# A change to a kernel

A Trainium2 kernel in raw Bass. Each change is traced through the code before it is run; then its result is given, and at the end why.

## The inputs

From the reference program:

~~~python
kernel_name = 'mk_gnn_ffn_d1_gnn_r8_f16b9f'
~~~

The reference program's inputs, by name, type and shape:

~~~text
x: float32 [6250, 256]
src: int32 [100000]
dst: int32 [100000]
edge_weight1: float32 [100000, 1]
L0_gnn_W_src: float32 [256, 256]
L0_gnn_W_dst: float32 [256, 256]
L0_gnn_att_src: float32 [4, 64]
L0_gnn_att_dst: float32 [4, 64]
L0_gnn_bias: float32 [256]
L0_gnn_ln_gamma: float32 [256]
L0_gnn_ln_beta: float32 [256]
L0_gnn_prelu_w: float32 [256]
L0_ffn_Wg: float32 [256, 8]
L0_ffn_bg: float32 [8]
L0_ffn_bias: float32 [8]
L0_ffn_W1: float32 [8, 256, 512]
L0_ffn_b1: float32 [8, 512]
L0_ffn_W2: float32 [8, 512, 256]
L0_ffn_b2: float32 [8, 256]
~~~

## The kernel

This version passes the check below. Parts that the changes do not touch are left out, as marked.

~~~python
import numpy as np
import concourse.bass as bass
from concourse import mybir
from contextlib import ExitStack
F32 = mybir.dt.float32
F32R = mybir.dt.float32r
I32 = mybir.dt.int32
I16 = mybir.dt.int16
BF16 = mybir.dt.bfloat16
ALU = mybir.AluOpType
ACT = mybir.ActivationFunctionType
AX = mybir.AxisListType
P = 128
N, D = 6250, 256
E = 100000
HEADS, HC = 4, 64
NEG_SLOPE, LN_EPS = 0.2, 1e-5
TILES = -(-N // P)
NP_ = TILES * P
PAD_NODE = NP_ - 1
CH = 7
CHUNKS = TILES // CH
ET = 8
SUP = ET * P
NSUP = -(-E // SUP)
EP = NSUP * SUP
ROW = D + HEADS
KD = D // P
NX, HID = 8, 512
KH = HID // P
GT = 4
GROUPS = TILES // GT
YB = 2
PARTS = 3
SLOTS = 4
TINY = 1e-30
assert TILES % CH == 0 and NSUP % SLOTS == 2 and TILES - GROUPS * GT == 1
def hold(engine, semaphore, value, passed):
    engine.wait_ge(semaphore, value)
    engine.sem_inc(passed, 1)
def build_program(nc, x, src_idx, dst_part, dst_row, W_src, W_dst, att_src, att_dst, bias, ln_gamma, ln_beta,
                  prelu_w, Wg, bg, gbias, W1, b1, W2, b2, out):
    x_tiles = x.rearrange("(t p) d -> p t d", p=P)
    out_tiles = out.rearrange("(t p) d -> p t d", p=P)
    table = nc.dram_tensor("h_src_table", [NP_, ROW], F32).ap()
    table_tiles = table.rearrange("(t p) c -> p t c", p=P)
    bounds_dram = nc.dram_tensor("bounds_dram", [NSUP, 2], I32).ap()
    dst16 = nc.dram_tensor("dst16", [NSUP, SUP], I16).ap()
    sums_dram = nc.dram_tensor("sums_dram", [NP_, ROW], F32).ap()
    sums_tiles = sums_dram.rearrange("(t p) c -> p t c", p=P)
    whole = ExitStack()
    with whole:
        def sb(name, shape, dt=F32, ctx=whole):
            return ctx.enter_context(nc.sbuf_tensor(name, shape, dt))
        def ps(name, shape, ctx):
            return ctx.enter_context(nc.psum_tensor(name, shape, F32))
        def sem(name):
            return whole.enter_context(nc.semaphore(name))
        ident = sb("ident", [P, P])
# ... lines 60 to 62 left out
        sp_passed, dve_passed, pe_passed, pool_passed = sem("sp_passed"), sem("dve_passed"), sem("pe_passed"), sem("pool_passed")
        acc_ctx = ExitStack()
        with acc_ctx:
# ... lines 66 to 99 left out
                ps_h = ps("ps_h", [P, 2, 512], c)
# ... lines 101 to 109 left out
                def _(sp):
                    sp.dma_start(rows[:], dst_row).then_inc(rows_in, 16)
                    sp.dma_start(dst_i[:], dst_part).then_inc(dst_in, 16)
                    with sp.Fori(0, CHUNKS) as g:
                        sp.dma_start(xs[:, bass.ds(g * CH, CH), :], x_tiles[:, bass.ds(g * CH, CH), :]).then_inc(x_in, 16)
                        hold(sp, x_in, g * 16 + 16, sp_passed)
                    sp.wait_ge(rows16_ready, 1)
                    sp.dma_start(dst16, rows16[:]).then_inc(dst16_out, 16)
                    sp.wait_ge(dst16_out, 16)
                    hold(sp, lohi_ready, 1, sp_passed)
                    sp.dma_start(bounds_dram, lohi_i[:]).then_inc(bounds_in, 16)
                    hold(sp, bounds_in, 16, sp_passed)
                    sp.dma_start(bounds[:], bounds_dram[None, :, :]).then_inc(bounds_in, 16)
                    hold(sp, bounds_in, 32, sp_passed)
                    with sp.Fori(0, CHUNKS) as g:
                        hold(sp, h_out, g * CH + CH + 1, sp_passed)
                        sp.dma_start(table_tiles[:, bass.ds(g * CH, CH), :], hs[:, bass.ds(g * CH, CH), :]).then_inc(table_out, 16)
                    hold(sp, table_out, 16 * CHUNKS, sp_passed)
# ... lines 128 to 149 left out
                def _(pool):
                    nc.gpsimd.memset(ident[:], 0.0)
                    nc.gpsimd.memset(eps[:], LN_EPS)
                    nc.gpsimd.iota(node_id_i[:], pattern=[[P, TILES + 1]], base=0, channel_multiplier=1)
                    nc.gpsimd.iota(col_id_i[:], pattern=[[1, P]], base=0, channel_multiplier=0)
                    pool.drain()
                    nc.gpsimd.tensor_copy(node_id[:], node_id_i[:])
                    nc.gpsimd.tensor_copy(col_id[:], col_id_i[:])
                    nc.gpsimd.affine_select(out=ident[:], in_=ident[:], compare_op=ALU.not_equal, fill=1.0, base=0,
                                            pattern=[[-1, P]], channel_multiplier=1)
                    pool.drain()
                    nc.gpsimd.memset(gmax_all[:], 0.0).then_inc(consts, 1)
                    nc.gpsimd.memset(acc[:], 0.0)
                    pool.wait_ge(consts, 1)
                    pool.wait_ge(gmax_ready, 1)
                    nc.gpsimd.partition_all_reduce(gmax_all[:], gmax[:], P, bass.bass_isa.ReduceOp.max).then_inc(gmax_done, 1)
# ... lines 166 to 230 left out
                def _(pe):
                    pe.sem_inc(xT_done, CH)
                    pe.sem_inc(h_done, CH)
                    pe.wait_ge(consts, 1)
                    pe.wait_ge(w_ready, 1)
                    with pe.Fori(0, CHUNKS) as g:
                        for j in range(CH):
                            t = g * CH + j
                            pe.wait_ge(xn_ready, t + 1)
                            for k in range(KD):
                                i = nc.tensor.transpose(ps_T[:, j % 2, k * P:(k + 1) * P], xn[:, j, k * P:(k + 1) * P], ident[:])
                            i.then_inc(xT_done, 1)
                            pe.wait_ge(xT_ready, t + 1)
                            pe.wait_ge(h_out, t + 1 if j == 0 else t)
                            for k in range(KD):
                                i = nc.tensor.matmul(ps_h[:, j % 2, 0:D + 2 * HEADS], xnT[:, j, k, :], w_aug[:, k, :],
                                                     start=(k == 0), stop=(k == KD - 1))
                            i.then_inc(h_done, 1)
            with edge_ctx:
                with ExitStack() as c:
# ... lines 251 to 270 left out
                    HALF = ET // 2
                    TURNS = (NSUP - 2) // SLOTS
# ... lines 273 to 278 left out
                    def ahead(s, u, i, k):
                        return s + k, (u + k) % SLOTS, i + (u + k) // SLOTS
# ... lines 281 to 285 left out
                    def _(sp):
                        for u in range(SLOTS):
                            sp.dma_start(idx[:, u, :], src_idx[u]).then_inc(idx_in[u], 16)
                        for u in range(2):
                            sp.dma_start(row_b[:, u, :], dst16[u:u + 1, :].partition_broadcast(P)).then_inc(row_in[u], 16)
                        with sp.Fori(0, (NSUP - SLOTS - 2) // SLOTS) as i:
                            for u in range(SLOTS):
                                s = i * SLOTS + u
                                hold(sp, row_used, s + 1, sp_passed)
                                sp.dma_start(row_b[:, u % 2, :], dst16[bass.ds(s + 2, 1), :].partition_broadcast(P)).then_inc(row_in[u % 2], 16)
                                hold(sp, gathered[u], i * (16 * ET) + 16 * ET, sp_passed)
                                sp.dma_start(idx[:, u, :], src_idx[bass.ds(s + SLOTS, 1)].rearrange("a p r -> (a p) r")).then_inc(idx_in[u], 16)
                        for s in range(NSUP - SLOTS - 2, NSUP - 2):
                            sp.wait_ge(row_used, s + 1)
                            sp.dma_start(row_b[:, s % 2, :], dst16[s + 2:s + 3, :].partition_broadcast(P)).then_inc(row_in[s % 2], 16)
                            if s + SLOTS < NSUP:
                                sp.wait_ge(gathered[s % SLOTS], (s // SLOTS + 1) * 16 * ET)
                                sp.dma_start(idx[:, s % SLOTS, :], src_idx[s + SLOTS]).then_inc(idx_in[s % SLOTS], 16)
                    @block.gpsimd
                    def _(pool):
                        def step(s, u, i, behind):
                            pool.wait_ge(idx_in[u], i * 16 + 16)
                            hold(pool, msg_used, s + 1, pool_passed)
                            for r in range(ET):
                                nc.gpsimd.indirect_dma_start(
                                    out=msg[:, u, r, :], out_offset=None, in_=table,
                                    in_offset=bass.IndirectOffsetOnAxis(ap=idx[:, u, r:r + 1], axis=0)
                                ).then_inc(gathered[u], 16)
                        steps(pool, step)
                    @block.scalar
                    def _(act):
                        def weigh(s, u):
                            act.wait_ge(score_ready, s + 1)
                            nc.scalar.activation(msg[:, u, :, D:ROW], score[:, u % 2, :, :], ACT.Exp).then_inc(p_ready, 1)
                        def step(s, u, i, behind):
                            if behind == 2:
                                weigh(*ahead(s, u, i, 2)[:2])
                        weigh(0, 0)
                        weigh(1, 1)
                        steps(act, step)
# ... lines 326 to 426 left out
                    def _(pe):
# ... lines 428 to 434 left out
                        W = PARTS * 2 * HEADS
# ... lines 436 to 486 left out
                def _(sp):
                    sp.dma_start(sums_tiles, acc[:, 0:TILES, :]).then_inc(acc_out, 16)
                    sp.wait_ge(acc_out, 16)
        with ExitStack() as c:
# ... lines 491 to 499 left out
            b1T = sb("b1T", [P, NX * KH], F32, c)
            b2_sb = sb("b2_sb", [NX, D], F32, c)
            vec = sb("vec", [P, 4, D], F32, c)
            ramp_i = sb("ramp_i", [P, GT, NX], I32, c)
            ramp = sb("ramp", [P, GT, NX], F32, c)
            sums = sb("sums", [P, GT, ROW], F32, c)
            xg = sb("xg", [P, GT, D], F32, c)
            tmp = sb("tmp", [P, GT, D], F32, c)
            rden = sb("rden", [P, GT, HEADS], F32, c)
            y = sb("y", [P, 2 * GT, D], F32, c)
            xTh = sb("xTh", [P, 2 * KD, GT * P], F32R, c)
            xTl = sb("xTl", [P, 2 * KD, GT * P], F32R, c)
            h32 = sb("h32", [P, KH, GT * P], F32, c)
            hh = sb("hh", [P, KH, GT * P], F32R, c)
            hl = sb("hl", [P, KH, GT * P], F32R, c)
            stats = sb("stats3", [P, GT, 6], F32, c)
            meanvar = sb("meanvar3", [P, GT, 2], F32, c)
            sd = sb("sd3", [P, GT], F32, c)
            rstd = sb("rstd3", [P, GT], F32, c)
            nmr = sb("nmr3", [P, GT], F32, c)
            logitT = sb("logitT", [NX, GT * P], F32, c)
            logit = sb("logit", [P, GT, NX], F32, c)
            work = sb("work", [P, GT, NX], F32, c)
            pick = sb("pick", [P, 2, GT, NX], F32, c)
# ... lines 524 to 526 left out
            wts = sb("wts", [P, 2, GT], F32, c)
            comb_new = sb("comb_new", [P, GT, NX], F32, c)
            comb = sb("comb", [P, 2 * GT, NX], F32, c)
            combT = sb("combT", [NX, GT, P], F32, c)
            ps_h = ps("ps_h3", [P, KH, 512], c)
            ps_y = ps("ps_y3", [P, YB, 512], c)
            ps_p = ps("ps_p3", [P, 2, 512], c)
            raw = h32[:, :, :].rearrange("p (u k) n -> p u (k n)", u=2)
            small_in, raw_in, raw_used, raw_hi = sem("small_in"), [sem("raw_in0"), sem("raw_in1")], sem("raw_used"), sem("raw_hi")
            ramp_ready, b1T_done, b1T_ready, weights_ready = sem("ramp_ready"), sem("b1T_done"), sem("b1T_ready"), sem("weights_ready")
            sums_in, xg_in, y_out = sem("sums_in"), sem("xg_in"), sem("y_out")
            rden_ready, o_ready, affine_ready, pos_ready, x1_ready = (sem("rden_ready"), sem("o_ready"), sem("affine_ready"),
                                                                      sem("pos_ready"), sem("x1_ready"))
            stats_ready, sd_ready, rstd_ready, norm_ready = sem("stats3_ready"), sem("sd3_ready"), sem("rstd3_ready"), sem("norm3_ready")
# ... lines 541 to 546 left out
            HU = NX * KH
            block = c.enter_context(nc.Block())
            def all_groups(engine, run):
                with engine.Fori(0, GROUPS - 1) as g:
                    run(g, GT, GT, g * (NX * GT))
                run(GROUPS - 1, GT, 1, (GROUPS - 1) * NX * GT)
                run(GROUPS, 1, 0, GROUPS * NX * GT)
            def at(tensor, g, slots, j=0, n=1):
                first_row = (g % 2) * slots + j
                rows_ = tensor[:, bass.ds(first_row, n), :]
                return rows_
            @block.sync
            def _(sp):
                sp.dma_start(wg[:], Wg.rearrange("(k p) n -> p k n", p=P)).then_inc(small_in, 16)
                sp.dma_start(gate_b[:, 0, :], bg.partition_broadcast(P)).then_inc(small_in, 16)
                sp.dma_start(gate_b[:, 1, :], gbias.partition_broadcast(P)).then_inc(small_in, 16)
                sp.dma_start(b1_rows[:], b1.rearrange("e (k p) -> (e k) p", p=P)).then_inc(small_in, 16)
                sp.dma_start(b2_sb[:], b2).then_inc(small_in, 16)
                for k, v in enumerate((bias, ln_gamma, ln_beta, prelu_w)):
                    sp.dma_start(vec[:, k, :], v.partition_broadcast(P)).then_inc(small_in, 16)
                def load_sums(tile, tiles):
                    sp.dma_start(sums[:, 0:tiles, :], sums_tiles[:, bass.ds(tile, tiles), :]).then_inc(sums_in, 16)
                def load_x(tile, tiles):
                    sp.dma_start(xg[:, 0:tiles, :], x_tiles[:, bass.ds(tile, tiles), :]).then_inc(xg_in, 16)
                load_sums(0, GT)
                load_x(0, GT)
                with sp.Fori(0, NX) as e:
                    sp.wait_ge(raw_used, 2 * e + 1)
                    sp.dma_start(raw[:, 0, :].rearrange("p (k n) -> p k n", k=KD),
                                 W1[bass.ds(e, 1)].rearrange("a (k p) n -> p (a k) n", p=P)).then_inc(raw_in[0], 16)
                    sp.wait_ge(raw_used, 2 * e + 2)
                    sp.dma_start(raw[:, 1, :].rearrange("p (k n) -> p k n", k=KH),
                                 W2[bass.ds(e, 1)].rearrange("a (k p) n -> p (a k) n", p=P)).then_inc(raw_in[1], 16)
                def run(g, tiles, tiles_next, sums_before):
                    if tiles_next:
                        hold(sp, x1_ready, g + 1, sp_passed)
                        load_sums(g * GT + GT, tiles_next)
                        load_x(g * GT + GT, tiles_next)
                    hold(sp, y_added, sums_before + NX * tiles + YB, sp_passed)
                    sp.dma_start(out_tiles[:, bass.ds(g * GT, tiles), :], at(y, g, GT, 0, tiles)).then_inc(y_out, 16)
                all_groups(sp, run)
                sp.wait_ge(y_out, 16 * (GROUPS + 1) + 32)
            @block.gpsimd
            def _(pool):
                pool.sem_inc(y_out, 32)
                nc.gpsimd.iota(ramp_i[:], pattern=[[0, GT], [1, NX]], base=-NX, channel_multiplier=0)
                pool.drain()
                nc.gpsimd.tensor_copy(ramp[:], ramp_i[:]).then_inc(ramp_ready, 1)
                pool.wait_ge(small_in, 16 * 9)
                def prepare(g, tiles):
                    def row(k):
                        return vec[:, k, :].unsqueeze(1).to_broadcast([P, tiles, D])
                    o = sums[:, 0:tiles, 0:D]
                    pool.wait_ge(rden_ready, g + 1)
                    for j in range(tiles):
                        oj = sums[:, j, 0:D].rearrange("p (h c) -> p h c", h=HEADS)
                        nc.gpsimd.tensor_tensor(oj, oj, rden[:, j, :].unsqueeze(2).to_broadcast([P, HEADS, HC]), ALU.mult)
                    pool.drain()
                    nc.gpsimd.tensor_tensor(o, o, row(0), ALU.add).then_inc(o_ready, 1)
                    pool.wait_ge(norm_ready, 2 * g + 1)
                    nc.gpsimd.tensor_tensor(o, o, row(1), ALU.mult)
                    pool.drain()
                    nc.gpsimd.tensor_tensor(o, o, row(2), ALU.add).then_inc(affine_ready, 1)
                    pool.wait_ge(pos_ready, g + 1)
                    pool.wait_ge(xg_in, 16 * g + 16)
                    nc.gpsimd.tensor_tensor(xg[:, 0:tiles, :], xg[:, 0:tiles, :], tmp[:, 0:tiles, :], ALU.add)
                    nc.gpsimd.tensor_scalar(o, o, 0.0, None, ALU.min)
                    pool.drain()
                    nc.gpsimd.tensor_tensor(o, o, row(3), ALU.mult)
                    pool.drain()
                    pool.wait_ge(y_out, 16 * g + 16)
                    nc.gpsimd.tensor_tensor(at(y, g, GT, 0, tiles), xg[:, 0:tiles, :], o, ALU.add).then_inc(x1_ready, 1)
                prepare(0, GT)
                def run(g, tiles, tiles_next, sums_before):
                    if tiles_next:
                        prepare(g + 1, tiles_next)
                all_groups(pool, run)
            @block.scalar
            def _(act):
                act.wait_ge(b1T_done, 1)
                nc.scalar.copy(b1T[:], ps_y[:, 0, 0:NX * KH]).then_inc(b1T_ready, 1)
                def deviation(n):
                    act.wait_ge(stats_ready, n + 1)
                    nc.scalar.activation(sd[:], meanvar[:, :, 1], ACT.Sqrt, bias=eps[:]).then_inc(sd_ready, 1)
                def normalise(g, tiles):
                    act.wait_ge(rstd_ready, 2 * g + 1)
                    for j in range(tiles):
                        i = nc.scalar.activation(sums[:, j, 0:D], sums[:, j, 0:D], ACT.Identity, bias=nmr[:, j:j + 1], scale=rstd[:, j:j + 1])
                    i.then_inc(norm_ready, 1)
                def positive(g, tiles):
                    act.wait_ge(affine_ready, g + 1)
                    nc.scalar.activation(tmp[:, 0:tiles, :], sums[:, 0:tiles, 0:D], ACT.Relu).then_inc(pos_ready, 1)
                def normalise_again(g, tiles):
                    act.wait_ge(rstd_ready, 2 * g + 2)
                    for j in range(tiles):
                        i = nc.scalar.activation(tmp[:, j, :], at(y, g, GT, j), ACT.Identity, bias=nmr[:, j:j + 1], scale=rstd[:, j:j + 1])
                    i.then_inc(norm_ready, 1)
                def high_parts(g, tiles):
                    act.wait_ge(xT_done, g + 1)
                    for k in range(KD):
                        nc.scalar.copy(at(xTh, g, KD, k)[:, :, 0:tiles * P], ps_p[:, k, 0:tiles * P]).then_inc(xh_ready, 1)
                def logits_out(g, tiles):
                    act.wait_ge(logitT_done, g + 1)
                    nc.scalar.copy(logitT[:, 0:tiles * P], ps_p[0:NX, 0, 0:tiles * P]).then_inc(logitT_ready, 1)
                def exponential(g, tiles):
                    act.wait_ge(gap_ready, g + 1)
                    nc.scalar.activation(wts[:, 1, 0:tiles], gap[:, 0:tiles], ACT.Exp).then_inc(e_ready, 1)
                def comb_out(g, tiles):
                    act.wait_ge(combT_done, g + 1)
                    nc.scalar.copy(combT[:, 0:tiles, :], ps_p[0:NX, 0, 0:tiles * P]).then_inc(combT_ready, 1)
                deviation(0)
                normalise(0, GT)
                positive(0, GT)
                with act.Fori(0, NX) as e:
                    for u, hi in enumerate((w1h, w2h)):
                        act.wait_ge(raw_in[u], 16 * e + 16)
                        nc.scalar.copy(hi[:, bass.ds(e, 1)].rearrange("p a k n -> p (a k n)"), raw[:, u, :]).then_inc(raw_hi, 1)
                deviation(1)
                normalise_again(0, GT)
                high_parts(0, GT)
                logits_out(0, GT)
                exponential(0, GT)
                comb_out(0, GT)
                def run(g, tiles, tiles_next, sums_before):
                    def hidden(e):
                        for k in range(KH):
                            n = e * KH + k
                            act.wait_ge(h_done, g * HU + n + 1)
                            act.wait_ge(hT_ready, g * HU + n + 1)
                            nc.scalar.activation(h32[:, k, 0:tiles * P], ps_h[:, k, 0:tiles * P], ACT.Relu,
                                                 bias=b1T[:, n:n + 1]).then_inc(h_out, 1)
                    hidden(0)
                    for e in range(NX):
                        if e + 1 < NX:
                            hidden(e + 1)
                        if not tiles_next:
                            continue
                        if e == 0:
                            deviation(2 * g + 2)
                            normalise(g + 1, tiles_next)
                        if e == 1:
                            positive(g + 1, tiles_next)
                        if e == 2:
                            deviation(2 * g + 3)
                            normalise_again(g + 1, tiles_next)
                        if e == 3:
                            high_parts(g + 1, tiles_next)
                            logits_out(g + 1, tiles_next)
                        if e == 4:
                            exponential(g + 1, tiles_next)
                        if e == 5:
                            comb_out(g + 1, tiles_next)
                all_groups(act, run)
            @block.vector
            def _(dve):
                dve.sem_inc(hT_ready, KH)
                dve.sem_inc(y_added, YB)
                dve.sem_inc(raw_used, 2)
                def denominators(g, tiles):
                    dve.wait_ge(sums_in, 16 * g + 16)
                    nc.vector.tensor_scalar(rden[:, 0:tiles, :], sums[:, 0:tiles, D:ROW], TINY, None, ALU.max)
                    dve.drain()
                    nc.vector.reciprocal(rden[:, 0:tiles, :], rden[:, 0:tiles, :]).then_inc(rden_ready, 1)
# ... lines 710 to 721 left out
                def first_statistics(g, tiles):
                    dve.drain()
                    dve.wait_ge(o_ready, g + 1)
                    statistics([sums[:, j, 0:D] for j in range(tiles)], 2 * g)
                def second_statistics(g, tiles):
                    dve.drain()
                    dve.wait_ge(x1_ready, g + 1)
                    statistics([at(y, g, GT, j) for j in range(tiles)], 2 * g + 1)
                def low_parts(g, tiles):
                    for k in range(KD):
                        dve.wait_ge(xh_ready, g * KD + k + 1)
                        nc.vector.tensor_tensor(at(xTl, g, KD, k)[:, :, 0:tiles * P], ps_p[:, k, 0:tiles * P].unsqueeze(1),
                                                at(xTh, g, KD, k)[:, :, 0:tiles * P].bitcast(F32), ALU.subtract).then_inc(xl_ready, 1)
# ... lines 735 to 759 left out
                def combine(g, tiles):
                    def wide(v):
                        return v.unsqueeze(2).to_broadcast([P, tiles, NX])
                    dve.wait_ge(e_ready, g + 1)
                    nc.vector.tensor_scalar(wts[:, 0, 0:tiles], wts[:, 1, 0:tiles], 1.0, None, ALU.add)
                    dve.drain()
                    nc.vector.reciprocal(wts[:, 0, 0:tiles], wts[:, 0, 0:tiles])
                    dve.drain()
                    nc.vector.tensor_tensor(wts[:, 1, 0:tiles], wts[:, 1, 0:tiles], wts[:, 0, 0:tiles], ALU.mult)
                    dve.drain()
                    for q in range(2):
                        pk = pick[:, q, 0:tiles, :]
                        nc.vector.tensor_tensor(pk, pk, wide(wts[:, q, 0:tiles]), ALU.mult)
                    dve.drain()
                    nc.vector.tensor_tensor(comb_new[:, 0:tiles, :], pick[:, 0, 0:tiles, :], pick[:, 1, 0:tiles, :], ALU.add)
                    dve.drain()
                    nc.vector.tensor_copy(at(comb, g, GT, 0, tiles), comb_new[:, 0:tiles, :]).then_inc(comb_ready, 1)
                def add_b2(g, tiles):
                    dve.wait_ge(b2_done, g + 1)
                    for j in range(tiles):
                        yj = at(y, g, GT, j)
                        i = nc.vector.tensor_tensor(yj, yj, ps_p[:, j // 2, (j % 2) * D:(j % 2 + 1) * D].unsqueeze(1), ALU.add)
                    i.then_inc(b2_added, 1)
# ... lines 783 to 790 left out
                nc.vector.tensor_tensor(wgl[:], wg[:], wgh[:].bitcast(F32), ALU.subtract)
                with dve.Fori(0, NX) as e:
                    for u, (hi, lo) in enumerate(((w1h, w1l), (w2h, w2l))):
                        hi_e = hi[:, bass.ds(e, 1)].rearrange("p a k n -> p (a k n)")
                        lo_e = lo[:, bass.ds(e, 1)].rearrange("p a k n -> p (a k n)")
                        dve.wait_ge(raw_hi, 2 * e + u + 1)
                        nc.vector.tensor_tensor(lo_e, raw[:, u, :], hi_e.bitcast(F32), ALU.subtract).then_inc(raw_used, 1)
                dve.drain().then_inc(weights_ready, 1)
                dve.wait_ge(ramp_ready, 1)
                second_statistics(0, GT)
# ... lines 801 to 804 left out
                def run(g, tiles, tiles_next, sums_before):
                    def split(e):
                        for k in range(KH):
                            dve.wait_ge(h_out, g * HU + (e + 1) * KH + k + 1)
                            if k == 0:
                                dve.wait_ge(y_done, sums_before + e * tiles + 1)
                            nc.vector.tensor_copy(hh[:, k, 0:tiles * P], h32[:, k, 0:tiles * P])
                            dve.drain()
                            nc.vector.tensor_tensor(hl[:, k, 0:tiles * P], h32[:, k, 0:tiles * P],
                                                    hh[:, k, 0:tiles * P].bitcast(F32), ALU.subtract).then_inc(hT_ready, 1)
                    def add_y(e):
                        for j in range(tiles):
                            dve.wait_ge(y_done, sums_before + e * tiles + j + 2)
                            yj = at(y, g, GT, j)
                            nc.vector.scalar_tensor_tensor(out=yj, in0=ps_y[:, (e * tiles + j) % YB, 0:D].unsqueeze(1),
                                                           scalar=at(comb, g, GT, j)[:, :, e:e + 1].rearrange("p a e -> p (a e)"), in1=yj,
                                                           op0=ALU.mult, op1=ALU.add).then_inc(y_added, 1)
                    dve.drain()
                    split(0)
                    for e in range(NX):
                        if tiles_next:
                            if e == 0:
                                denominators(g + 1, tiles_next)
                            if e == 3:
                                low_parts(g + 1, tiles_next)
                            if e == 4:
                                choose(g + 1, tiles_next)
                            if e == 5:
                                combine(g + 1, tiles_next)
                            if e == 6:
                                add_b2(g + 1, tiles_next)
                        add_y(e)
                        if e + 1 < NX:
                            split(e + 1)
                        if tiles_next:
                            if e == 0:
                                first_statistics(g + 1, tiles_next)
                            if e == 2:
                                second_statistics(g + 1, tiles_next)
                all_groups(dve, run)
            @block.tensor
            def _(pe):
                pe.sem_inc(y_done, 1)
                pe.sem_inc(h_out, KH)
                pe.wait_ge(small_in, 16 * 9)
                nc.tensor.transpose(ps_y[:, 0, 0:NX * KH], b1_rows[:], ident[0:NX * KH, 0:NX * KH]).then_inc(b1T_done, 1)
                pe.wait_ge(b1T_ready, 1)
                pe.wait_ge(weights_ready, 1)
                def three(out_, ah, al, bh, bl, start, stop):
                    nc.tensor.matmul(out_, ah, bh, start=start, stop=False)
                    nc.tensor.matmul(out_, ah, bl, start=False, stop=False)
                    return nc.tensor.matmul(out_, al, bh, start=False, stop=stop)
                def xT(part, g, k, cols):
                    return at(part, g, KD, k)[:, :, 0:cols]
                def transpose_x(g, tiles):
                    pe.wait_ge(norm_ready, 2 * g + 2)
                    if not isinstance(g, int) or g > 0:
                        pe.wait_ge(b2_added, g)
                    for k in range(KD):
                        for j in range(tiles):
                            i = nc.tensor.transpose(ps_p[:, k, j * P:(j + 1) * P], tmp[:, j, k * P:(k + 1) * P], ident[:])
                    i.then_inc(xT_done, 1)
                def gate(g, tiles):
                    pe.wait_ge(xl_ready, g * KD + KD)
                    for k in range(KD):
                        i = three(ps_p[0:NX, 0, 0:tiles * P], wgh[:, k, :], wgl[:, k, :], xT(xTh, g, k, tiles * P), xT(xTl, g, k, tiles * P),
                                  k == 0, k == KD - 1)
                    i.then_inc(logitT_done, 1)
                def gate_back(g, tiles):
                    hold(pe, logitT_ready, g + 1, pe_passed)
                    for j in range(tiles):
                        i = nc.tensor.transpose(ps_p[:, 1, j * NX:(j + 1) * NX], logitT[:, j * P:(j + 1) * P], ident[0:NX, 0:NX])
                    i.then_inc(logit_done, 1)
                def transpose_comb(g, tiles):
                    pe.wait_ge(comb_ready, g + 1)
                    for j in range(tiles):
                        i = nc.tensor.transpose(ps_p[0:NX, 0, j * P:(j + 1) * P], comb_new[:, j, :], ident[:])
                    i.then_inc(combT_done, 1)
                def times_b2(g, tiles):
                    pe.wait_ge(combT_ready, g + 1)
                    for j in range(tiles):
                        i = nc.tensor.matmul(ps_p[:, j // 2, (j % 2) * D:(j % 2 + 1) * D], combT[:, j, :], b2_sb[:], start=True, stop=True)
                    i.then_inc(b2_done, 1)
                transpose_x(0, GT)
                gate(0, GT)
# ... lines 890 to 892 left out
                def run(g, tiles, tiles_next, sums_before):
                    def first_layer(e):
                        for m in range(KH):
                            n = e * KH + m
                            pe.wait_ge(h_out, g * HU + n + 1)
                            for k in range(KD):
                                i = three(ps_h[:, m, 0:tiles * P], w1h[:, e, k, m * P:(m + 1) * P], w1l[:, e, k, m * P:(m + 1) * P],
                                          xT(xTh, g, k, tiles * P), xT(xTl, g, k, tiles * P), k == 0, k == KD - 1)
                            i.then_inc(h_done, 1)
                    def second_layer(e):
                        for j in range(tiles):
                            pe.wait_ge(y_added, sums_before + e * tiles + j + 1)
                            for k in range(KH):
                                if j == 0:
                                    pe.wait_ge(hT_ready, g * HU + e * KH + k + 1 + KH)
                                i = three(ps_y[:, (e * tiles + j) % YB, 0:D], hh[:, k, j * P:(j + 1) * P], hl[:, k, j * P:(j + 1) * P],
                                          w2h[:, e, k, :], w2l[:, e, k, :], k == 0, k == KH - 1)
                            i.then_inc(y_done, 1)
                    first_layer(0)
                    for e in range(NX):
                        if e + 1 < NX:
                            first_layer(e + 1)
                        if tiles_next:
                            if e == 3:
                                transpose_x(g + 1, tiles_next)
                            if e == 4:
                                gate_back(g + 1, tiles_next)
                            if e == 5:
                                transpose_comb(g + 1, tiles_next)
                            if e == 6:
                                times_b2(g + 1, tiles_next)
                        second_layer(e)
                        if tiles_next and e == 3:
                            gate(g + 1, tiles_next)
                all_groups(pe, run)
def kernel(**inputs):
    import concourse.bacc as bacc
    from concourse.bass_utils import run_bass_kernel_spmd
# ... lines 931 to 951 left out
    args = [nc.dram_tensor(k, v.shape, mybir.dt.from_np(v.dtype), kind="ExternalInput").ap() for k, v in arrays.items()]
    args.append(nc.dram_tensor("out_x", (NP_, D), F32, kind="ExternalOutput").ap())
# ... lines 954 to 957 left out
~~~

## The check

Each version is built for the chip and then run in the instruction-level simulator with its race detector on. The run must end, and the outputs must be finite and agree with the reference within bounds. A version can fail by a data race, a semaphore race, a deadlock, NaN or inf, wrong values, a read of memory that it has not written, or a refusal by the build. The simulator fills memory that was never written with NaN and refuses most reads of bytes that still belong to an earlier tile.

## Change 1, to the kernel above

~~~diff
--- before.py
+++ after.py
@@ -31,6 +31,7 @@
 GT = 4
 GROUPS = TILES // GT
 YB = 2
+YC = GT + 1
 PARTS = 3
 SLOTS = 4
 TINY = 1e-30
@@ -503,21 +504,20 @@
             ramp_i = sb("ramp_i", [P, GT, NX], I32, c)
             ramp = sb("ramp", [P, GT, NX], F32, c)
             sums = sb("sums", [P, GT, ROW], F32, c)
-            xg = sb("xg", [P, GT, D], F32, c)
             tmp = sb("tmp", [P, GT, D], F32, c)
             rden = sb("rden", [P, GT, HEADS], F32, c)
             y = sb("y", [P, 2 * GT, D], F32, c)
             xTh = sb("xTh", [P, 2 * KD, GT * P], F32R, c)
             xTl = sb("xTl", [P, 2 * KD, GT * P], F32R, c)
-            h32 = sb("h32", [P, KH, GT * P], F32, c)
-            hh = sb("hh", [P, KH, GT * P], F32R, c)
-            hl = sb("hl", [P, KH, GT * P], F32R, c)
+            hh = sb("hh", [P, 2 * KH, GT * P], F32R, c)
+            hl = sb("hl", [P, 2 * KH, GT * P], F32R, c)
+            h32 = sb("h32", [P, 2, GT * P], F32, c)
             stats = sb("stats3", [P, GT, 6], F32, c)
             meanvar = sb("meanvar3", [P, GT, 2], F32, c)
             sd = sb("sd3", [P, GT], F32, c)
             rstd = sb("rstd3", [P, GT], F32, c)
             nmr = sb("nmr3", [P, GT], F32, c)
-            logitT = sb("logitT", [NX, GT * P], F32, c)
+            eight_rows = sb("eight_rows", [NX, GT * P], F32, c)
             logit = sb("logit", [P, GT, NX], F32, c)
             work = sb("work", [P, GT, NX], F32, c)
             pick = sb("pick", [P, 2, GT, NX], F32, c)
@@ -527,14 +527,13 @@
             wts = sb("wts", [P, 2, GT], F32, c)
             comb_new = sb("comb_new", [P, GT, NX], F32, c)
             comb = sb("comb", [P, 2 * GT, NX], F32, c)
-            combT = sb("combT", [NX, GT, P], F32, c)
             ps_h = ps("ps_h3", [P, KH, 512], c)
             ps_y = ps("ps_y3", [P, YB, 512], c)
             ps_p = ps("ps_p3", [P, 2, 512], c)
-            raw = h32[:, :, :].rearrange("p (u k) n -> p u (k n)", u=2)
+            raw = h32
             small_in, raw_in, raw_used, raw_hi = sem("small_in"), [sem("raw_in0"), sem("raw_in1")], sem("raw_used"), sem("raw_hi")
             ramp_ready, b1T_done, b1T_ready, weights_ready = sem("ramp_ready"), sem("b1T_done"), sem("b1T_ready"), sem("weights_ready")
-            sums_in, xg_in, y_out = sem("sums_in"), sem("xg_in"), sem("y_out")
+            sums_in, x3_in, y_out = sem("sums_in"), sem("x3_in"), sem("y_out")
             rden_ready, o_ready, affine_ready, pos_ready, x1_ready = (sem("rden_ready"), sem("o_ready"), sem("affine_ready"),
                                                                       sem("pos_ready"), sem("x1_ready"))
             stats_ready, sd_ready, rstd_ready, norm_ready = sem("stats3_ready"), sem("sd3_ready"), sem("rstd3_ready"), sem("norm3_ready")
@@ -555,6 +554,9 @@
                 first_row = (g % 2) * slots + j
                 rows_ = tensor[:, bass.ds(first_row, n), :]
                 return rows_
+            def quarter(weights, e, q):
+                part = weights[:, bass.ds(e, 1)].rearrange("p a k n -> p (a k n)")
+                return part[:, q * GT * P:(q + 1) * GT * P]
             @block.sync
             def _(sp):
                 sp.dma_start(wg[:], Wg.rearrange("(k p) n -> p k n", p=P)).then_inc(small_in, 16)
@@ -566,29 +568,31 @@
                     sp.dma_start(vec[:, k, :], v.partition_broadcast(P)).then_inc(small_in, 16)
                 def load_sums(tile, tiles):
                     sp.dma_start(sums[:, 0:tiles, :], sums_tiles[:, bass.ds(tile, tiles), :]).then_inc(sums_in, 16)
-                def load_x(tile, tiles):
-                    sp.dma_start(xg[:, 0:tiles, :], x_tiles[:, bass.ds(tile, tiles), :]).then_inc(xg_in, 16)
+                def load_x(g, tiles):
+                    sp.dma_start(at(y, g, GT, 0, tiles), x_tiles[:, bass.ds(g * GT, tiles), :]).then_inc(x3_in, 16)
                 load_sums(0, GT)
                 load_x(0, GT)
                 with sp.Fori(0, NX) as e:
-                    sp.wait_ge(raw_used, 2 * e + 1)
-                    sp.dma_start(raw[:, 0, :].rearrange("p (k n) -> p k n", k=KD),
-                                 W1[bass.ds(e, 1)].rearrange("a (k p) n -> p (a k) n", p=P)).then_inc(raw_in[0], 16)
-                    sp.wait_ge(raw_used, 2 * e + 2)
-                    sp.dma_start(raw[:, 1, :].rearrange("p (k n) -> p k n", k=KH),
-                                 W2[bass.ds(e, 1)].rearrange("a (k p) n -> p (a k) n", p=P)).then_inc(raw_in[1], 16)
+                    for q in range(2):
+                        sp.wait_ge(raw_used, 4 * e + q + 1)
+                        sp.dma_start(raw[:, q, :].rearrange("p (a n) -> p a n", a=1), W1[bass.ds(e, 1), q * P:(q + 1) * P].rearrange("a p n -> p a n")).then_inc(raw_in[q], 16)
+                    for q in range(2):
+                        sp.wait_ge(raw_used, 4 * e + q + 3)
+                        sp.dma_start(raw[:, q, :].rearrange("p (k n) -> p k n", n=D),
+                                     W2[bass.ds(e, 1), q * (HID // 2):(q + 1) * (HID // 2)].rearrange("a (k p) n -> p (a k) n", p=P)).then_inc(raw_in[q], 16)
                 def run(g, tiles, tiles_next, sums_before):
                     if tiles_next:
                         hold(sp, x1_ready, g + 1, sp_passed)
                         load_sums(g * GT + GT, tiles_next)
-                        load_x(g * GT + GT, tiles_next)
+                        hold(sp, y_out, 16 * g + 16, sp_passed)
+                        load_x(g + 1, tiles_next)
                     hold(sp, y_added, sums_before + NX * tiles + YB, sp_passed)
                     sp.dma_start(out_tiles[:, bass.ds(g * GT, tiles), :], at(y, g, GT, 0, tiles)).then_inc(y_out, 16)
                 all_groups(sp, run)
-                sp.wait_ge(y_out, 16 * (GROUPS + 1) + 32)
+                sp.wait_ge(y_out, 16 * (GROUPS + 1) + 16)
             @block.gpsimd
             def _(pool):
-                pool.sem_inc(y_out, 32)
+                pool.sem_inc(y_out, 16)
                 nc.gpsimd.iota(ramp_i[:], pattern=[[0, GT], [1, NX]], base=-NX, channel_multiplier=0)
                 pool.drain()
                 nc.gpsimd.tensor_copy(ramp[:], ramp_i[:]).then_inc(ramp_ready, 1)
@@ -607,15 +611,15 @@
                     nc.gpsimd.tensor_tensor(o, o, row(1), ALU.mult)
                     pool.drain()
                     nc.gpsimd.tensor_tensor(o, o, row(2), ALU.add).then_inc(affine_ready, 1)
-                    pool.wait_ge(pos_ready, g + 1)
-                    pool.wait_ge(xg_in, 16 * g + 16)
-                    nc.gpsimd.tensor_tensor(xg[:, 0:tiles, :], xg[:, 0:tiles, :], tmp[:, 0:tiles, :], ALU.add)
+                    hold(pool, pos_ready, g + 1, pool_passed)
                     nc.gpsimd.tensor_scalar(o, o, 0.0, None, ALU.min)
                     pool.drain()
                     nc.gpsimd.tensor_tensor(o, o, row(3), ALU.mult)
                     pool.drain()
-                    pool.wait_ge(y_out, 16 * g + 16)
-                    nc.gpsimd.tensor_tensor(at(y, g, GT, 0, tiles), xg[:, 0:tiles, :], o, ALU.add).then_inc(x1_ready, 1)
+                    nc.gpsimd.tensor_tensor(o, o, tmp[:, 0:tiles, :], ALU.add)
+                    pool.drain()
+                    pool.wait_ge(x3_in, 16 * g + 16)
+                    nc.gpsimd.tensor_tensor(at(y, g, GT, 0, tiles), at(y, g, GT, 0, tiles), o, ALU.add).then_inc(x1_ready, 1)
                 prepare(0, GT)
                 def run(g, tiles, tiles_next, sums_before):
                     if tiles_next:
@@ -647,20 +651,21 @@
                         nc.scalar.copy(at(xTh, g, KD, k)[:, :, 0:tiles * P], ps_p[:, k, 0:tiles * P]).then_inc(xh_ready, 1)
                 def logits_out(g, tiles):
                     act.wait_ge(logitT_done, g + 1)
-                    nc.scalar.copy(logitT[:, 0:tiles * P], ps_p[0:NX, 0, 0:tiles * P]).then_inc(logitT_ready, 1)
+                    nc.scalar.copy(eight_rows[:, 0:tiles * P], ps_p[0:NX, 0, 0:tiles * P]).then_inc(logitT_ready, 1)
                 def exponential(g, tiles):
                     act.wait_ge(gap_ready, g + 1)
                     nc.scalar.activation(wts[:, 1, 0:tiles], gap[:, 0:tiles], ACT.Exp).then_inc(e_ready, 1)
                 def comb_out(g, tiles):
                     act.wait_ge(combT_done, g + 1)
-                    nc.scalar.copy(combT[:, 0:tiles, :], ps_p[0:NX, 0, 0:tiles * P]).then_inc(combT_ready, 1)
+                    nc.scalar.copy(eight_rows[:, 0:tiles * P], ps_p[0:NX, 0, 0:tiles * P]).then_inc(combT_ready, 1)
                 deviation(0)
                 normalise(0, GT)
                 positive(0, GT)
                 with act.Fori(0, NX) as e:
                     for u, hi in enumerate((w1h, w2h)):
-                        act.wait_ge(raw_in[u], 16 * e + 16)
-                        nc.scalar.copy(hi[:, bass.ds(e, 1)].rearrange("p a k n -> p (a k n)"), raw[:, u, :]).then_inc(raw_hi, 1)
+                        for q in range(2):
+                            act.wait_ge(raw_in[q], 32 * e + 16 * u + 16)
+                            nc.scalar.copy(quarter(hi, e, q), raw[:, q, :]).then_inc(raw_hi, 1)
                 deviation(1)
                 normalise_again(0, GT)
                 high_parts(0, GT)
@@ -669,11 +674,14 @@
                 comb_out(0, GT)
                 def run(g, tiles, tiles_next, sums_before):
                     def hidden(e):
+                        act.wait_ge(y_done, sums_before + (YC + (e - 1) * tiles if e else 1))
                         for k in range(KH):
                             n = e * KH + k
+                            slot = (e % 2) * KH + k
                             act.wait_ge(h_done, g * HU + n + 1)
+                            nc.scalar.activation(hh[:, slot, 0:tiles * P], ps_h[:, k, 0:tiles * P], ACT.Relu, bias=b1T[:, n:n + 1])
                             act.wait_ge(hT_ready, g * HU + n + 1)
-                            nc.scalar.activation(h32[:, k, 0:tiles * P], ps_h[:, k, 0:tiles * P], ACT.Relu,
+                            nc.scalar.activation(h32[:, k % 2, 0:tiles * P], ps_h[:, k, 0:tiles * P], ACT.Relu,
                                                  bias=b1T[:, n:n + 1]).then_inc(h_out, 1)
                     hidden(0)
                     for e in range(NX):
@@ -681,26 +689,26 @@
                             hidden(e + 1)
                         if not tiles_next:
                             continue
-                        if e == 0:
+                        if e == 1:
                             deviation(2 * g + 2)
                             normalise(g + 1, tiles_next)
-                        if e == 1:
+                        if e == 2:
                             positive(g + 1, tiles_next)
-                        if e == 2:
+                        if e == 3:
                             deviation(2 * g + 3)
                             normalise_again(g + 1, tiles_next)
-                        if e == 3:
+                        if e == 4:
                             high_parts(g + 1, tiles_next)
                             logits_out(g + 1, tiles_next)
-                        if e == 4:
+                        if e == 5:
                             exponential(g + 1, tiles_next)
-                        if e == 5:
+                        if e == 6:
                             comb_out(g + 1, tiles_next)
                 all_groups(act, run)
             @block.vector
             def _(dve):
-                dve.sem_inc(hT_ready, KH)
                 dve.sem_inc(y_added, YB)
+                dve.sem_inc(hT_ready, 2)
                 dve.sem_inc(raw_used, 2)
                 def denominators(g, tiles):
                     dve.wait_ge(sums_in, 16 * g + 16)
@@ -791,10 +799,9 @@
                 nc.vector.tensor_tensor(wgl[:], wg[:], wgh[:].bitcast(F32), ALU.subtract)
                 with dve.Fori(0, NX) as e:
                     for u, (hi, lo) in enumerate(((w1h, w1l), (w2h, w2l))):
-                        hi_e = hi[:, bass.ds(e, 1)].rearrange("p a k n -> p (a k n)")
-                        lo_e = lo[:, bass.ds(e, 1)].rearrange("p a k n -> p (a k n)")
-                        dve.wait_ge(raw_hi, 2 * e + u + 1)
-                        nc.vector.tensor_tensor(lo_e, raw[:, u, :], hi_e.bitcast(F32), ALU.subtract).then_inc(raw_used, 1)
+                        for q in range(2):
+                            dve.wait_ge(raw_hi, 4 * e + 2 * u + q + 1)
+                            nc.vector.tensor_tensor(quarter(lo, e, q), raw[:, q, :], quarter(hi, e, q).bitcast(F32), ALU.subtract).then_inc(raw_used, 1)
                 dve.drain().then_inc(weights_ready, 1)
                 dve.wait_ge(ramp_ready, 1)
                 second_statistics(0, GT)
@@ -805,16 +812,13 @@
                 def run(g, tiles, tiles_next, sums_before):
                     def split(e):
                         for k in range(KH):
+                            slot = (e % 2) * KH + k
                             dve.wait_ge(h_out, g * HU + (e + 1) * KH + k + 1)
-                            if k == 0:
-                                dve.wait_ge(y_done, sums_before + e * tiles + 1)
-                            nc.vector.tensor_copy(hh[:, k, 0:tiles * P], h32[:, k, 0:tiles * P])
-                            dve.drain()
-                            nc.vector.tensor_tensor(hl[:, k, 0:tiles * P], h32[:, k, 0:tiles * P],
-                                                    hh[:, k, 0:tiles * P].bitcast(F32), ALU.subtract).then_inc(hT_ready, 1)
+                            nc.vector.tensor_tensor(hl[:, slot, 0:tiles * P], h32[:, k % 2, 0:tiles * P],
+                                                    hh[:, slot, 0:tiles * P].bitcast(F32), ALU.subtract).then_inc(hT_ready, 1)
                     def add_y(e):
                         for j in range(tiles):
-                            dve.wait_ge(y_done, sums_before + e * tiles + j + 2)
+                            dve.wait_ge(y_done, sums_before + e * tiles + j + 1 + YC)
                             yj = at(y, g, GT, j)
                             nc.vector.scalar_tensor_tensor(out=yj, in0=ps_y[:, (e * tiles + j) % YB, 0:D].unsqueeze(1),
                                                            scalar=at(comb, g, GT, j)[:, :, e:e + 1].rearrange("p a e -> p (a e)"), in1=yj,
@@ -822,29 +826,28 @@
                     dve.drain()
                     split(0)
                     for e in range(NX):
-                        if tiles_next:
-                            if e == 0:
-                                denominators(g + 1, tiles_next)
-                            if e == 3:
-                                low_parts(g + 1, tiles_next)
-                            if e == 4:
-                                choose(g + 1, tiles_next)
-                            if e == 5:
-                                combine(g + 1, tiles_next)
-                            if e == 6:
-                                add_b2(g + 1, tiles_next)
-                        add_y(e)
                         if e + 1 < NX:
                             split(e + 1)
-                        if tiles_next:
-                            if e == 0:
-                                first_statistics(g + 1, tiles_next)
-                            if e == 2:
-                                second_statistics(g + 1, tiles_next)
+                        if tiles_next and e == 4:
+                            low_parts(g + 1, tiles_next)
+                        add_y(e)
+                        if not tiles_next:
+                            continue
+                        if e == 0:
+                            denominators(g + 1, tiles_next)
+                        if e == 1:
+                            first_statistics(g + 1, tiles_next)
+                        if e == 3:
+                            second_statistics(g + 1, tiles_next)
+                        if e == 5:
+                            choose(g + 1, tiles_next)
+                            combine(g + 1, tiles_next)
+                        if e == 7:
+                            add_b2(g + 1, tiles_next)
                 all_groups(dve, run)
             @block.tensor
             def _(pe):
-                pe.sem_inc(y_done, 1)
+                pe.sem_inc(y_done, YC)
                 pe.sem_inc(h_out, KH)
                 pe.wait_ge(small_in, 16 * 9)
                 nc.tensor.transpose(ps_y[:, 0, 0:NX * KH], b1_rows[:], ident[0:NX * KH, 0:NX * KH]).then_inc(b1T_done, 1)
@@ -873,7 +876,7 @@
                 def gate_back(g, tiles):
                     hold(pe, logitT_ready, g + 1, pe_passed)
                     for j in range(tiles):
-                        i = nc.tensor.transpose(ps_p[:, 1, j * NX:(j + 1) * NX], logitT[:, j * P:(j + 1) * P], ident[0:NX, 0:NX])
+                        i = nc.tensor.transpose(ps_p[:, 1, j * NX:(j + 1) * NX], eight_rows[:, j * P:(j + 1) * P], ident[0:NX, 0:NX])
                     i.then_inc(logit_done, 1)
                 def transpose_comb(g, tiles):
                     pe.wait_ge(comb_ready, g + 1)
@@ -883,7 +886,7 @@
                 def times_b2(g, tiles):
                     pe.wait_ge(combT_ready, g + 1)
                     for j in range(tiles):
-                        i = nc.tensor.matmul(ps_p[:, j // 2, (j % 2) * D:(j % 2 + 1) * D], combT[:, j, :], b2_sb[:], start=True, stop=True)
+                        i = nc.tensor.matmul(ps_p[:, j // 2, (j % 2) * D:(j % 2 + 1) * D], eight_rows[:, j * P:(j + 1) * P], b2_sb[:], start=True, stop=True)
                     i.then_inc(b2_done, 1)
                 transpose_x(0, GT)
                 gate(0, GT)
@@ -904,26 +907,26 @@
                             pe.wait_ge(y_added, sums_before + e * tiles + j + 1)
                             for k in range(KH):
                                 if j == 0:
-                                    pe.wait_ge(hT_ready, g * HU + e * KH + k + 1 + KH)
-                                i = three(ps_y[:, (e * tiles + j) % YB, 0:D], hh[:, k, j * P:(j + 1) * P], hl[:, k, j * P:(j + 1) * P],
+                                    pe.wait_ge(hT_ready, g * HU + e * KH + k + 3)
+                                slot = (e % 2) * KH + k
+                                i = three(ps_y[:, (e * tiles + j) % YB, 0:D], hh[:, slot, j * P:(j + 1) * P], hl[:, slot, j * P:(j + 1) * P],
                                           w2h[:, e, k, :], w2l[:, e, k, :], k == 0, k == KH - 1)
                             i.then_inc(y_done, 1)
                     first_layer(0)
                     for e in range(NX):
                         if e + 1 < NX:
                             first_layer(e + 1)
-                        if tiles_next:
-                            if e == 3:
-                                transpose_x(g + 1, tiles_next)
-                            if e == 4:
-                                gate_back(g + 1, tiles_next)
-                            if e == 5:
-                                transpose_comb(g + 1, tiles_next)
-                            if e == 6:
-                                times_b2(g + 1, tiles_next)
+                        if tiles_next and e == 4:
+                            transpose_x(g + 1, tiles_next)
+                        if tiles_next and e == 5:
+                            gate_back(g + 1, tiles_next)
                         second_layer(e)
-                        if tiles_next and e == 3:
+                        if tiles_next and e == 4:
                             gate(g + 1, tiles_next)
+                        if tiles_next and e == 6:
+                            transpose_comb(g + 1, tiles_next)
+                        if tiles_next and e == 7:
+                            times_b2(g + 1, tiles_next)
                 all_groups(pe, run)
 def kernel(**inputs):
     import concourse.bacc as bacc
~~~

### Trace

1. The diff, in order.
- `YC = GT + 1 = 5` is new, a head start for `y_done`.
- `xg` and `combT` go; `hh` and `hl` double to 2*KH = 8 rows; `h32` shrinks to 2 rows; `logitT` becomes `eight_rows`, shared by the logits and comb.
- `raw = h32`; `xg_in` becomes `x3_in`.
- `quarter` slices 512 columns of an expert's weights. SP, ACT and DVE move weights in four pieces per expert.
- `load_x` lands in `y`; the `y_out` head start is 16.
- Pool adds `tmp` into `o`, then `o` into `y`.
- ACT `hidden` writes `hh` and then `h32`, with a new `y_done` wait; its helpers move one e later.
- DVE: `hT_ready` starts at 2, `split` loses its drain and its `y_done` wait, `split(e+1)` precedes `add_y(e)`, helpers move.
- PE: `y_done` starts at 5, slots alternate by e, helpers move.

2. Space. Weights take 4 x 32768 = 131072 bytes per partition. `hh` and `hl` take 32768, `xTh` and `xTl` 16384, `y` 8192, `vec` 4096, `tmp` 4096, `h32` 4096, `sums` 4160, `eight_rows` 2048, `b2_sb` 1024. That makes 207936. The small printed tiles (`ident` 512, `comb` 256, `pick` 256, `ramp`, `logit`, `work`, `comb_new`, `b1T` and the like) add roughly 2 to 3 KiB, and a few declarations are left out. Against about 212992 this fits, though the left-out part cannot be totalled.

3. Weight pieces. W1[e] is [256, 512]: q takes 128 rows, which is k = q, columns q*512 of the quarter. W2[e] is [512, 256]: q takes 256 rows, k = 2q and 2q+1, again 512 columns. Waits with a head start of 2: at e=3, W1 q=0 waits for 13, so 11 consumed; W2 q=0 of e=2 was consumption 11. W2 q=0 at e=3 waits for 15, so 13 consumed, and W1 q=0 of e=3 is the 13th. ACT waits for `32 * e + 16 * u + 16` on `raw_in[q]`; the next load on that semaphore needs `raw_used`, which follows `raw_hi`. Only one load per semaphore is in flight. After the weights, `h32` is next written by `hidden` after `h_done`, and PE's `first_layer` starts after `weights_ready`.

4. x in `y`. `load_x(g + 1)` waits for `y_out` at 16g+16, so outputs 0..g-1 are complete; slot (g+1)%2 was last sent out by output g-1. For g=0 the head start suffices and slot 1 is unused. Pool waits for `x3_in` at 16g+16 before the add. The last wait is 16*13+16, matching 13 outputs. `tmp` is now read later by Pool, but its next writer, `normalise_again`, follows `stats_ready`, which follows `x1_ready`. Each Pool step on `o` has a drain between. This part holds.

5. `hh` slots. Is slot e%2 free when ACT writes it? For e=0 the wait is sums_before+1; minus 5, sums_before-4 tiles are done, so the previous group's expert 6 is finished (its tiles are 4, also before group 12). e=1: sums_before tiles done, expert 7 of the previous group. e=2: sums_before+tiles, expert 0 done. `hl` follows `h_out`, which follows that same wait.

6. `h32` has two rows. ACT waits for `hT_ready` at g*HU+n+1; minus 2, split n-2 is done, and k%2 = n%2. PE waits for `g * HU + e * KH + k + 3`, so split n is done; `hh` is earlier in that chain. `ps_h[:, k]` is read twice by ACT before `h_out`; PE's reuse needs chunk n-4 of `h_out`. Closed.

7. `eight_rows` and `ps_p`. `comb_out` waits for `combT_done`, issued on PE after `gate_back` read the logits, and the skill page on TensorE says matmuls complete in program order. The next `logits_out` needs `gate`, after `times_b2`. Bank 0 was drained by `logits_out` (`logitT_ready` is waited for in `gate_back`). Bank 1 is read by `choose`, left out, before `comb_ready`. `transpose_x(g + 1)` waits for `b2_added` at g+1. These close.

8. Is there a cycle? At e=4 PE does `first_layer(5)`, `transpose_x`, `second_layer(4)`, `gate`. ACT does `hidden(5)` (needs second layer 3), then `high_parts`, `logits_out`. DVE does `split(5)`, `low_parts`, `add_y(4)`. At e=5 `choose` and `combine` follow `add_y(5)`, while ACT has passed `hidden(6)` and waits in `exponential`. At e=6 `hidden(7)` precedes `comb_out`, and `split(7)` precedes `add_y(6)`, so `second_layer(6)` can end and reach `transpose_comb`. At e=7 `times_b2` precedes `add_b2`. No circular wait.

9. `add_y` reads and writes the same `y` row for each expert. What orders `add_y(e)` before `add_y(e+1)`, now that the drain in `split` is gone? With tiles=4, tile t+4 on PE waits for `y_added`, which implies t+2 adds done, so tile t is included. This orders all full groups. The drain at the head of `run` covers `add_b2` before the first add.

10. Group 12 has tiles=1, tiles_next=0, sums_before=384. All eight adds go to one row of `y`. PE for expert e waits for `y_added` at 384+e+1, with head start 2: adds through expert e-2 are done. So this path leaves expert e-1 open. For e up to 6, `split(e+1)` stands between: its chunk 2 waits for `hidden` chunk 2, which waits for `hT_ready` of chunk 0 of that same split, a DVE instruction behind the earlier add. With DVE completing in order, that closes experts 0 to 6.

11. Expert 7 of group 12. DVE's loop at e=6 issues `split(7)` and then `add_y(6)`. At e=7 `if e + 1 < NX` is false and no helper runs, so the very next instruction is `add_y(7)`. Its wait is `y_done` at 384+7+0+1+5 = 397, tile 391 done. PE's tile 391 waited for `y_added` at 392, i.e. 390 real adds, the last being expert 5's. Expert 6's add is the 391st, and nothing on the way to `add_y(7)` waits for it. `split(7)` was issued before it, so `hT_ready` does not cover it either.

12. Thus `add_y(7)` reads `yj` as `in1` while `add_y(6)` may still be writing it, two adjacent VectorE instructions. The Trainium skill's VectorE page warns that same-engine read-after-write without a semaphore is not safe and can read stale data. In the old order `split(7)`, with its `dve.drain()` per chunk, stood between these two adds. The PE wait gives time but not an order.

13. Weighing. Steps 3 to 9 close, and the space total looks sufficient. Step 11 is an unordered pair present on every schedule, in the last group only. Numbers would probably still come out right in the simulator, so the expected first failure is the race detector reporting the write of `y` by `add_y(6)` against the read by `add_y(7)`.

Verdict before the run: it fails with a data race (chance of passing: 15 in 100).

### Result

The version failed with a data race.

~~~text
RaceCondition: Single-core race (core 0)
READ(y) without proper synchronization with prior op WRITE(y) which is DVE instruction #2918, but this READ is only synchronized with DVE instructions through #2917.
Prior Instruction I-4904 : DVE TensorScalarPtr wait:S[y3_done]>=396 out=[dt.float32@y_set:[[2048, 128], [1, 256]]] in=[dt.float32@ps_y3_set:[[1024, 128], [1, 256]], dt.float32@comb_set+6:[[64, 128], [1, 1]], dt.float32@y_set:[[2048, 128], [1, 256]]] op0=AluOpType.mult reverse0=False op1=AluOpType.add reverse1=False apply_transpose=False is_tensor_scalar_addr=False is_scalar_tensor_tensor=True is_tensor_tensor_scan=False negate_second_output=False  update:S[y3_added]++1
Current Instruction I-4906 : DVE TensorScalarPtr wait:S[y3_done]>=397 out=[dt.float32@y_set:[[2048, 128], [1, 256]]] in=[dt.float32@ps_y3_set+512:[[1024, 128], [1, 256]], dt.float32@comb_set+7:[[64, 128], [1, 1]], dt.float32@y_set:[[2048, 128], [1, 256]]] op0=AluOpType.mult reverse0=False op1=AluOpType.add reverse1=False apply_transpose=False is_tensor_scalar_addr=False is_scalar_tensor_tensor=True is_tensor_tensor_scan=False negate_second_output=False  update:S[y3_added]++1
~~~

## Trying a fix

Step 11 found it: I-4904 (`S[y3_done]>=396`, `comb_set+6`) is `add_y(6)` of group 12, and I-4906 (397, `comb_set+7`) is `add_y(7)`. The read of `y` is ordered only through #2917; the write is #2918. A drain between one-tile adds is missing.

~~~diff
--- before.py
+++ after.py
@@ -833,4 +833,5 @@
                         add_y(e)
                         if not tiles_next:
+                            dve.drain()
                             continue
                         if e == 0:
~~~

In group 12 every `add_y` is now followed by a drain, so `add_y(7)` starts after the write of `add_y(6)`, and the earlier one-tile pairs are covered too. Full groups keep the `y_added` chain of step 9. No count or space total changes, and a drain on DVE waits for no other engine. The reported pair stands at the end of the last group, so little code remains that could hide a second fault. Chance of passing: 93 in 100.

The patched version passed the check.

The run confirms that the reported pair is now ordered and that nothing later fails the check; the patched version was not run on a chip. The patch cures the fault by adding real order. It orders more than needed: of the eight drains in group 12, only the one after `add_y(6)` closes an open pair. The pairs among experts 0 to 6 were already closed in step 10, and the last drain precedes no add. Nothing of the change is given up.

## Why change 1 failed

A VectorE instruction that reads what an earlier one wrote has to be ordered after that write, for example by a wait or a drain that covers it: the message reports that this order is missing. Before the change, the drains inside `split(7)` stood between these adds. The last tile's wait for `hT_ready` on PE covered `add_y(6)` too, because `split(7)` came after it, so it is the reorder, and not the loss of the drains alone, that opened the pair. The PSUM page says a drain waits for an idle engine. The VectorE page measured stale scalar operands and tile tails, not an equal elementwise pattern, so harm on a chip is possible but not shown.

The trace in hindsight. The trace's forecast was right. Step 11 decided it, and its 397, 391, 392 and 390 recount correctly.

Step 4 is false in "Each Pool step on `o` has a drain between": no drain stands between the `row(2)` add and the `ALU.min`, where `hold(pool, pos_ready, g + 1, pool_passed)` orders them through `affine_ready` and `pos_ready`, nor between the `row(0)` add and the `row(1)` multiply, where `norm_ready` does; its conclusion stands.

Step 2 rested on left-out weight declarations, and steps 4 and 7 on `statistics` and `choose`. The first result settles that the build found space and that the run reached the last expert of the last group with no earlier fault reported. The pass of the patched version shows that no second fault was hidden behind it in the check.

To carry over. When a reorder moves a block from between two instructions of one engine that touch the same bytes, at least one of them writing, recount what still orders the two. Do it also for the smallest tile count and for the last loop trip, where conditional work between them can vanish.
